# A change to a kernel

A Trainium2 kernel in raw Bass. Each change is traced through the code before it is run; then its result is given, and at the end why.

## The inputs

The reference program's inputs, by name, type and shape:

~~~text
L0_attn_a_x: float32 [2, 512, 256]
L0_attn_a_block_values: float32 [128, 64, 64, 16]
L0_attn_a_cols: int32 [128]
L0_attn_a_rows: int32 [128]
L0_attn_b_Wq: float32 [2048, 256]
L0_attn_b_Wk: float32 [512, 256]
L0_attn_b_Wv: float32 [512, 256]
L0_attn_b_Wo: float32 [256, 2048]
L0_attn_b_q_scale: float32 [128]
L0_attn_b_k_scale: float32 [128]
L0_ffn_gate_w: float32 [16, 256]
L0_ffn_w13: float32 [16, 352, 256]
L0_ffn_w2: float32 [16, 256, 176]
L0_ffn_sw13: float32 [704, 256]
L0_ffn_sw2: float32 [256, 352]
~~~

## The kernel

This version passes the check below. Parts that the changes do not touch are left out, as marked.

~~~python
from contextlib import ExitStack
import concourse.bass as bass
from concourse import mybir
F32 = mybir.dt.float32
F32R = mybir.dt.float32r
BF16 = mybir.dt.bfloat16
I32 = mybir.dt.int32
ALU = mybir.AluOpType
ACT = mybir.ActivationFunctionType
AX_X = mybir.AxisListType.X
P = 128
B, C, D = 2, 512, 256
NT = B * C // P
GC = C // P
KH = D // P
# ... lines 16 to 31 left out
NU = B * REP
NQ = C // P
# ... lines 34 to 116 left out
def conv_phase(nc, cm, pm, ps, ins, following, prefetch, first_weights):
    with ExitStack() as ctx:
# ... lines 119 to 430 left out
        def tensor(t):
# ... lines 432 to 450 left out
            def products(st, c, r, half=None, last=False, apart=False):
                w, tap = pair_index(c, 2 * r), st * 2
                batch = slice(0, B) if half is None else slice(half, half + 1)
# ... lines 454 to 544 left out
def attention_weights(cm, pm):
# ... lines 546 to 549 left out
    s = {n: cm(f"qkv_{n}") for n in ("w_in", "wq_hi_done", "wq_lo_done", "wkv_hi_done", "wkv_lo_done")}
# ... lines 551 to 555 left out
    def round_q(a, raw):
# ... lines 557 to 563 left out
    return dict(parts=(q_hi, q_lo, kv_hi, kv_lo), s=s, round_kv=round_kv, round_q=round_q, low_kv=low_kv, low_q=low_q)
def ffn_phase(nc, cm, pm, ps, ins, tag, factors, turn_banks, unfinished, prefetched, following, qkv, first_weights, ended, closing, out):
    with ExitStack() as ctx:
        sb = lambda n, s, d: ctx.enter_context(nc.sbuf_tensor(f"{tag}_{n}", s, d))
        xt_hi, xt_lo, xt_hi_done, xt_done, ln = layernorm_engines(tag, factors, [ps[i] for i in turn_banks], 0 if unfinished["turned"] else 2, unfinished["added"],
                                                               ctx, nc, cm, pm, ps)
        WC = KH * 2 * P
        wraw = [sb(f"wraw{i}", [P, WC + D], F32) for i in range(2)]
# ... lines 572 to 582 left out
        qkv_raw = sb("qkv_raw", [P, KH * (REP + 2) * HD], F32) if qkv is not None else None
# ... lines 584 to 600 left out
        w_in = [cm(f"{tag}_w_in{i}") for i in range(2)]
        X = pm["X"]
        pg, pu, py = ps[0:4:2], ps[1:4:2], ps[4:8]
# ... lines 604 to 609 left out
        def sync(sp):
            def load(m, slot, w13, w2, rows):
                sp.dma_start(wraw[slot][:, 0:KH * 2 * rows], w13).then_inc(w_in[slot], 16)
                sp.dma_start(wraw[slot][0:rows, WC:WC + D], w2).then_inc(w_in[slot], 16)
# ... lines 614 to 619 left out
            if qkv is not None:
                sp.dma_start(qkv_raw[:], ins["wqkv"][0]).then_inc(qkv["s"]["w_in"], 16)
# ... lines 622 to 630 left out
            if out is not None:
# ... lines 632 to 649 left out
        def columns(part):
            return (slice(0, HALF), 0) if part is None else (slice(part * HALF // 2, (part + 1) * HALF // 2), part)
        def raw_views(m, slot, rows):
            if isinstance(m, int) and m == 0:
                return pm["first_w"][:, 0:FIRST_W2], pm["first_w"][0:rows, FIRST_W2:FIRST_W2 + D]
            return wraw[slot][:, 0:KH * 2 * rows], wraw[slot][0:rows, WC:WC + D]
        def scalar(a):
            def round_w13(m, slot, use, rows, reuse):
                if use is not None:
                    a.wait_ge(w_in[slot], 32 * (use - (slot == 0)))
# ... lines 660 to 705 left out
            ln["scalar"](a, (0,))
            ln["scalar"](a, (1,))
# ... lines 708 to 725 left out
            if qkv is not None:
                a.wait_ge(qkv["s"]["w_in"], 16)
                qkv["round_q"](a, qkv_raw)
            round_h(n + 1, 1, 3, P, True)
            silu(n + 2, 0, P, True)
            if qkv is not None:
                qkv["round_kv"](a, qkv_raw)
# ... lines 733 to 737 left out
            if qkv is not None:
                a.activation(table[:], pm["ones"][:], ACT.Exp)
        def gpsimd(g):
# ... lines 741 to 756 left out
            def scale_set(n, half, st, part=None):
# ... lines 758 to 760 left out
                if part is None:
# ... lines 762 to 792 left out
            if following is not None:
                qkv["low_q"](g, qkv_raw, 0)
            scale_set(n + 2, 0, 1)
            if following is not None:
                qkv["low_kv"](g, qkv_raw, 0)
            for part in range(2):
                scale_set(n + 3, 1, 1, part)
            if following is not None:
# ... lines 801 to 817 left out
        def vector(v):
            unfinished["finish"](v, ln["low_half"])
            ln["low_half"](v, 1)
# ... lines 821 to 907 left out
            if following is not None:
# ... lines 909 to 916 left out
            if following is not None:
# ... lines 918 to 921 left out
        def tensor(t):
# ... lines 923 to 936 left out
            def gate_up(n, half, m, slot, rows, reuse):
# ... lines 938 to 954 left out
                for gu, q, out_rows, w, x in products:
                    if isinstance(n, int) and n == 0 and gu == 0 and q == 2 * KH + (KH - 1) * unfinished["turned"]:
                        ln["tensor"](t, 1)
# ... lines 958 to 999 left out
            if not unfinished["turned"]:
                ln["tensor"](t, 0)
# ... lines 1002 to 1047 left out
def attention_phase(nc, cm, pm, ps, ins, factors, unfinished, qkv, following, prefetch, first_weights, ended):
    with ExitStack() as ctx:
        sb = lambda n, s, d: ctx.enter_context(nc.sbuf_tensor(f"at_{n}", s, d))
        xt_hi, xt_lo, xt_hi_done, xt_done, ln = layernorm_engines("at", factors, [ps[i] for i in (4, 6, 5, 7)], 3, unfinished["added"], ctx, nc, cm, pm,
                                                               ps)
        GW = (REP + 2) * HD
        wraw = sb("wraw", [P, KH * GW], F32)
        wq_hi, wq_lo, wkv_hi, wkv_lo = qkv["parts"]
# ... lines 1056 to 1073 left out
        s = {n: cm(f"at_{n}") for n in (
            "scale_in", "scale_ready", "o_in", "acc_free", "wo_hi_done", "wo_lo_done", "kv_ready", "ksum_done", "ksum_eps_done", "krs_done", "kn_done", "kt_ready",
            "kt_hi_done", "kt_lo_done", "v_hi_done", "v_lo_done", "q_ready", "q_rows_done", "qsq_done", "qt_ready",
            "qt_hi_done", "qt_lo_done", "qk_eps_ready", "qrs_done", "s_ready", "max_done", "bias_done", "exp_done", "rec_done",
            "prob_done", "pt_ready", "pt_hi_done", "pt_lo_done", "o_ready", "ot_hi_done", "ot_lo_done", "y_ready")}
        s.update(qkv["s"])
        X = pm["X"]
        S_BANK = ((0, 0), (0, P), (1, 0), (2, 0))
        AHEAD = NQ + 1
        HALVES = [HD >> i for i in range(1, HD.bit_length())]
        QSQ_STEPS = 2 + len(HALVES)
        Q_BANK, T_BANK, O_BANK = 3, 4, 7
        Y_BANKS = {False: (4, 5, 6, 7), True: (3, 0, 6, 7)}
        KV_BANK = (0, 1, 2, 3)
        FIRST_KV_BANK, FIRST_KT_BANK, FIRST_Q_BANK = (0, 1, 4, 5), (2, 7), (3, 2, 6, 3)
        T_CUTS = (0, TOFF[1], TOFF[2], TOFF[4])
        def opening(g):
            return isinstance(g, int) and g == 0
        def kv_bank(g, q):
            return ps[FIRST_KV_BANK[q] if opening(g) else KV_BANK[q]]
        def kt_bank(g, b):
            return ps[FIRST_KT_BANK[b] if opening(g) else b]
        def tile_at(k):
            n = AHEAD + k
            return n, n // NQ % B, n % NQ
        def has_tile(k, last):
            return k < NU and not (last and k + AHEAD >= B * NQ)
        def steps_of(k):
            return (k if k < NU else None, k - 1 if 1 <= k <= NU else None, k - 2 if 2 <= k <= NU else None,
                    k + 1 if k + 1 < NU else None)
        def sync(sp):
            ended(sp)
            sp.dma_start(scales[:, 0:1], ins["q_scale"].rearrange("(d a) -> d a", a=1)).then_inc(s["scale_in"], 16)
            sp.dma_start(scales[:, 1:2], ins["k_scale"].rearrange("(d a) -> d a", a=1)).then_inc(s["scale_in"], 16)
            sp.dma_start(oraw[:], ins["wo"][0]).then_inc(s["o_in"], 16)
            prefetch[0](sp)
            with sp.Fori(1, NKV) as g:
                sp.wait_ge(s["wkv_lo_done"], g)
                sp.wait_ge(s["wq_lo_done"], g)
                sp.dma_start(wraw[:], ins["wqkv"][bass.ds(g, 1)].rearrange("a p f -> (a p) f")).then_inc(s["w_in"], 16)
                sp.wait_ge(s["wo_lo_done"], g * 2)
                sp.dma_start(oraw[:], ins["wo"][bass.ds(g, 1)].rearrange("a p f -> (a p) f")).then_inc(s["o_in"], 16)
        def scalar(a):
            def round_kv_weights(g):
                a.wait_ge(s["w_in"], g * 16 + 16)
                qkv["round_kv"](a, wraw)
            def square_keys(g, banks):
                for q in banks:
                    a.wait_ge(s["kv_ready"], g * 4 + (q + 1))
                    kv = kv_bank(g, q)[:].rearrange("p (t f) -> p t f", t=2)
                    for j in range(2):
                        tt = 2 * q + j
                        a.activation(ksq[:, tt, :], kv[:, j, 0:HD], ACT.Square, accum_out=ksum[:, tt:tt + 1])\
                         .then_inc(s["ksum_done"], 1)
            def round_values(g, banks=range(4)):
                for q in banks:
                    kv = kv_bank(g, q)[:].rearrange("p (t f) -> p t f", t=2)
                    a.activation(v_hi[:, 2 * q:2 * q + 2, :], kv[:, :, HD:2 * HD], ACT.Copy).then_inc(s["v_hi_done"], 1)
            def copy_rows(g, n, b, j, bank=Q_BANK):
                a.wait_ge(s["q_ready"], g * B * NQ + (n + 1))
                a.activation(q_rows[:, b, j, :], ps[bank][:], ACT.Copy).then_inc(s["q_rows_done"], 1)
            def query(g, u):
                a.wait_ge(s["qt_ready"], g * NU + (u + 1))
                a.activation(qt_hi[:, u % 2, :], ps[Q_BANK][:], ACT.Copy).then_inc(s["qt_hi_done"], 1)
            def round_keys(g, b):
                a.wait_ge(s["kt_ready"], g * B + (b + 1))
                a.activation(kt_hi[:, b, :], kt_bank(g, b)[:], ACT.Copy, scale=kq_scale[:, 0:1]).then_inc(s["kt_hi_done"], 1)
            def open_group(g):
                for b in range(B):
                    round_keys(g, b)
                query(g, 0)
            def output(g, u):
                a.wait_ge(s["o_ready"], g * NU + (u + 1))
                a.activation(ot_hi[:, u, :], ps[O_BANK][:], ACT.Copy).then_inc(s["ot_hi_done"], 1)
# ... lines 1148 to 1158 stand in the diff
                            n = P * (j + 1)
                            a.activation(prob[:, sl, POFF[j]:POFF[j + 1]], ps[bank][:, col:col + n], ACT.Exp,
                                         bias=sbias[:, sl, j:j + 1],
                                         scale=qrs[:, score // REP, score % REP, j:j + 1],
# ... lines 1163 to 1170 stand in the diff
                        output(g, value)
                    if turn is not None:
                        for c in range(3):
                            a.wait_ge(s["pt_ready"], g * 3 * NU + (3 * turn + c + 1))
                            n = T_CUTS[c + 1] - T_CUTS[c]
                            a.activation(pt_hi[:, turn % 2, T_CUTS[c]:T_CUTS[c + 1]], ps[T_BANK + c][:, 0:n], ACT.Copy)\
                             .then_inc(s["pt_hi_done"], 1)
                    if k == 1:
                        a.wait_ge(s["o_in"], g * 16 + 16)
                        a.wait_ge(s["acc_free"], g * 4 + 4)
                        a.activation(wo_hi[:].rearrange("p h d -> p (h d)"), oraw[:], ACT.Copy)\
# ... lines 1182 to 1191 stand in the diff
                    square_keys(g + 1, (2, 3))
                else:
                    first_weights["round"](a)
                output(g, NU - 1)
                if not last:
                    round_values(g + 1)
                    open_group(g + 1)
                    group_steps(g + 1, (0,), False)
            ln["scalar"](a, (0,))
# ... lines 1201 to 1210 stand in the diff
            copy_rows(0, NQ, 1, 0)
            square_keys(0, (2, 3))
            round_values(0, (2, 3))
            group_steps(0, (0,), False)
            with a.Fori(0, NKV - 1) as g:
                group(g, False)
            group(NKV - 1, True)
            a.activation(pm["spare"][:], ones[:], ACT.Silu)
        def gpsimd(p):
            def key_factors(g, batches=range(B)):
                for b in batches:
                    part = slice(b * NQ, (b + 1) * NQ)
                    p.wait_ge(s["ksum_eps_done"], g * B + (b + 1))
                    p.tensor_tensor(krs[:, part], ksum_eps[:, part], pm["minus_half"][:, part], ALU.pow)\
                     .then_inc(s["krs_done"], 1)
            def query_factors(g, n, b, j):
                n = g * B * NQ + n
                p.wait_ge(s["q_rows_done"], n + 1)
                if not isinstance(n, int) or n >= 1:
                    p.wait_ge(s["qrs_done"], n)
                rows = q_rows[:, b, j, :].rearrange("p (h d) -> p h d", h=REP)
                p.tensor_tensor(qsq[:], rows, rows, ALU.mult).then_inc(s["qsq_done"], 1)
                for i, width in enumerate(HALVES):
                    p.wait_ge(s["qsq_done"], n * QSQ_STEPS + (i + 1))
                    p.tensor_tensor(qsq[:, :, 0:width], qsq[:, :, 0:width], qsq[:, :, width:2 * width], ALU.add)\
                     .then_inc(s["qsq_done"], 1)
                p.wait_ge(s["qsq_done"], n * QSQ_STEPS + QSQ_STEPS - 1)
                p.tensor_tensor(qsq[:, :, 0], qsq[:, :, 0], qk_eps[:], ALU.add).then_inc(s["qsq_done"], 1)
                p.wait_ge(s["qsq_done"], (n + 1) * QSQ_STEPS)
                p.tensor_tensor(qrs[:, b, :, j], qsq[:, :, 0], pm["minus_half"][:, 0:REP], ALU.pow)\
                 .then_inc(s["qrs_done"], 1)
            def behind_probabilities(g, u):
                p.wait_ge(s["prob_done"], g * NU * NQ + NQ * (u + 1))
            def low_output_weights(g, part):
                p.wait_ge(s["wo_hi_done"], g + 1)
                heads = slice(part * REP // 2, (part + 1) * REP // 2)
                cols = slice(heads.start * D, heads.stop * D)
                p.tensor_tensor(wo_lo[:, heads, :].rearrange("p h d -> p (h d)"), oraw[:, cols],
                                wo_hi[:, heads, :].rearrange("p h d -> p (h d)").bitcast(F32), ALU.subtract)\
                 .then_inc(s["wo_lo_done"], 1)
            def steps(g, ks, last):
                for k in ks:
                    if k in (3, 4):
                        behind_probabilities(g, k - 1)
                        low_output_weights(g, k - 3)
                    if has_tile(k, last):
                        query_factors(g, *tile_at(k))
                    if k == 2 and not last:
                        qkv["low_q"](p, wraw, g + 1)
                    if k == 5 and not last:
                        behind_probabilities(g, k - 1)
                        qkv["low_kv"](p, wraw, g + 1)
            def group(g, last):
                steps(g, range(2, NU), last)
                if not last:
                    key_factors(g + 1)
                    steps(g + 1, range(2), False)
            factors["powers"](p, 1)
            key_factors(0, (0,))
            p.memset(qk_eps[:], HD * QK_EPS).then_inc(s["qk_eps_ready"], 1)
            p.wait_ge(s["qk_eps_ready"], 1)
            for j in range(NQ):
                query_factors(0, j, 0, j)
            key_factors(0, (1,))
            query_factors(0, NQ, 1, 0)
# ... lines 1276 to 1282 left out
        def add_output(v, g, q, last=False):
# ... lines 1284 to 1293 left out
        def vector(v):
# ... lines 1295 to 1299 left out
            def normal_keys(g, b):
                v.wait_ge(s["krs_done"], g * B + (b + 1))
                for tt in range(b * NQ, (b + 1) * NQ):
                    if tt % 2 == 0:
                        v.wait_ge(s["v_hi_done"], g * 4 + (tt // 2 + 1))
                    kv = kv_bank(g, tt // 2)[:].rearrange("p (t f) -> p t f", t=2)
                    v.tensor_scalar(kn[:, tt, :], kv[:, tt % 2, 0:HD], krs[:, tt:tt + 1], None, ALU.mult)\
                     .then_inc(s["kn_done"], 1)
            def values_low(g, b):
                for q in (2 * b, 2 * b + 1):
                    kv = kv_bank(g, q)[:].rearrange("p (t f) -> p t f", t=2)
                    v.tensor_tensor(v_lo[:, 2 * q:2 * q + 2, :], kv[:, :, HD:2 * HD],
                                    v_hi[:, 2 * q:2 * q + 2, :].bitcast(F32), ALU.subtract)\
                     .then_inc(s["v_lo_done"], 1)
            def keys_and_values(g):
                for b in range(B):
                    normal_keys(g, b)
                    values_low(g, b)
            def query_low(g, u):
                v.wait_ge(s["qt_hi_done"], g * NU + (u + 1))
                v.tensor_tensor(qt_lo[:, u % 2, :], ps[Q_BANK][:], qt_hi[:, u % 2, :].bitcast(F32), ALU.subtract)\
                 .then_inc(s["qt_lo_done"], 1)
            def keys_low(g, b):
                v.wait_ge(s["kt_hi_done"], g * B + (b + 1))
                v.scalar_tensor_tensor(out=kt_lo[:, b, :], in0=kt_bank(g, b)[:], scalar=kq_scale[:, 0:1],
                                       in1=kt_hi[:, b, :].bitcast(F32), op0=ALU.mult, op1=ALU.subtract)\
                 .then_inc(s["kt_lo_done"], 1)
            def open_group(g):
                for b in range(B):
                    keys_low(g, b)
                query_low(g, 0)
            def output_low(g, u):
                v.wait_ge(s["ot_hi_done"], g * NU + (u + 1))
                v.tensor_tensor(ot_lo[:, u, :], ps[O_BANK][:], ot_hi[:, u, :].bitcast(F32),
                                ALU.subtract).then_inc(s["ot_lo_done"], 1)
            def transposed_low(g, u, cuts):
                for c in cuts:
                    v.wait_ge(s["pt_hi_done"], g * 3 * NU + (3 * u + c + 1))
                    n = T_CUTS[c + 1] - T_CUTS[c]
                    dst = slice(T_CUTS[c], T_CUTS[c + 1])
                    v.tensor_tensor(pt_lo[:, u % 2, dst], ps[T_BANK + c][:, 0:n],
                                    pt_hi[:, u % 2, dst].bitcast(F32), ALU.subtract)\
                     .then_inc(s["pt_lo_done"], 1)
            def maxima(g, u, tiles):
                sl = u % 2
                for j in tiles:
                    bank, col = S_BANK[j]
                    v.wait_ge(s["s_ready"], g * NU * NQ + (NQ * u + (NQ if j < 2 else NQ - j)))
                    v.tensor_reduce(smax[:, sl, j:j + 1], ps[bank][:, col:col + P * (j + 1)], AX_X, ALU.max)\
                     .then_inc(s["max_done"], 1)
                v.wait_ge(s["qrs_done"], g * NU + NQ * (u // REP + 1))
                v.wait_ge(s["max_done"], g * NU * NQ + (NQ * u + NQ - j))
                v.scalar_tensor_tensor(out=sbias[:, sl, j:j + 2], in0=smax[:, sl, j:j + 2], scalar=-1.0,
                                       in1=qrs[:, u // REP, u % REP, j:j + 2], op0=ALU.mult, op1=ALU.mult)\
                 .then_inc(s["bias_done"], 1)
            def probabilities(g, u, tiles=range(NQ)):
                sl = u % 2
                if 0 in tiles:
                    v.wait_ge(s["exp_done"], g * NU * NQ + NQ * (u + 1))
                    v.reciprocal(rrec[:, sl, :], rsum[:, sl, :]).then_inc(s["rec_done"], 1)
                    v.wait_ge(s["rec_done"], g * NU + (u + 1))
                for j in tiles:
                    pj = prob[:, sl, POFF[j]:POFF[j + 1]]
                    v.tensor_scalar(pj, pj, rrec[:, sl, j:j + 1], None, ALU.mult).then_inc(s["prob_done"], 1)
            def group_steps(g, ks, pending):
                for k in ks:
# ... lines 1366 to 1371 stand in the diff
                        maxima(g, score, (3, 2))
                    if first:
                        normal_keys(g, 1)
                    if k == 1:
                        probabilities(g, 0, (2, 3))
                    if value is not None:
                        transposed_low(g, value, (1,))
                    if score is not None:
                        maxima(g, score, (1, 0))
                    if value is not None:
                        transposed_low(g, value, (2,))
                    if first:
                        values_low(g, 1)
                    if second:
# ... lines 1386 to 1399 stand in the diff
                group_steps(g, range(2, NU + 1), False)
                if not last:
                    key_sums(g + 1, 0)
                transposed_low(g, NU - 1, (0, 1, 2))
                if not last:
                    key_sums(g + 1, 1)
                output_low(g, NU - 1)
                if not last:
                    keys_and_values(g + 1)
                for q in range(2):
                    add_output(v, g, q, last)
                if not last:
                    open_group(g + 1)
                if last:
                    v.wait_ge(s["acc_free"], g * 4 + 6)
                    following["statistics"](v, range(HT))
                    following["variances"](v, 0)
                add_output(v, g, 2, last)
                if not last:
                    group_steps(g + 1, (0, 1), True)
                else:
                    v.wait_ge(s["acc_free"], g * 4 + 7)
                    following["statistics"](v, range(HT, NT - 2))
                    following["variances"](v, 1)
                    following["normalize"](v, 0)
                    following["normalize"](v, 1)
            unfinished["finish"](v, ln["low_half"])
            v.wait_ge(s["scale_in"], 32)
# ... lines 1428 to 1435 stand in the diff
            key_sums(0, 1)
            group_steps(0, (0, 1), False)
            with v.Fori(0, NKV - 1) as g:
                v.wait_ge(s["acc_free"], g * 4 + 4)
                group(g, False)
            v.wait_ge(s["acc_free"], 4 * NKV)
            group(NKV - 1, True)
        def tensor(t):
            def triple(dst, lhs, rhs, start, stop, in_opened_bank=False):
                (lh, ll), (rh, rl) = lhs, rhs
                for q, (l, r) in enumerate(((lh, rh), (ll, rh), (lh, rl))):
                    m = t.matmul(dst, l, r, start=start and q == 0, stop=stop and q == 2,
                                 skip_group_check=in_opened_bank)
                return m
            def keys_and_values(g, banks):
                for q in banks:
                    for j in range(2):
                        tok = slice((2 * q + j) * P, (2 * q + j + 1) * P)
                        for k in range(KH):
                            m = triple(kv_bank(g, q)[:, j * 2 * HD:(j + 1) * 2 * HD],
                                       (xt_hi[:, k, tok], xt_lo[:, k, tok]),
                                       (wkv_hi[:, k, :], wkv_lo[:, k, :]), k == 0, k == KH - 1)
                    m.then_inc(s["kv_ready"], 1)
            def first_keys_and_values(banks, ready, between=None):
                def products(q, k, pairs, first, last):
                    steps = [(j, x, w) for j in range(2) for x, w in pairs]
                    for n, (j, x, w) in enumerate(steps):
                        tok = slice((2 * q + j) * P, (2 * q + j + 1) * P)
                        m = t.matmul(kv_bank(0, q)[:, j * 2 * HD:(j + 1) * 2 * HD], x[:, k, tok], w[:, k, :],
                                     start=first and n == 0, stop=last and n == len(steps) - 1,
                                     skip_group_check=True)
                    return m
                for k in range(KH):
                    t.wait_ge(xt_hi_done, ready + k + 1)
                    for q in banks:
                        products(q, k, ((xt_hi, wkv_hi), (xt_hi, wkv_lo)), k == 0, False)
                if between is not None:
                    between()
                for k in range(KH):
                    t.wait_ge(xt_done, ready + k + 1)
                    for q in banks:
                        m = products(q, k, ((xt_lo, wkv_hi),), False, k == KH - 1)
                        if k == KH - 1:
                            m.then_inc(s["kv_ready"], 1)
            def first_rows(tiles, low):
                for j in tiles:
                    tok = slice(j * P, (j + 1) * P)
                    steps = [(k, xt_lo, wq_hi) for k in range(KH)] if low else \
                            [(k, xt_hi, w) for k in range(KH) for w in (wq_hi, wq_lo)]
                    for n, (k, x, w) in enumerate(steps):
                        m = t.matmul(ps[FIRST_Q_BANK[j]][:], x[:, k, tok], w[:, k, :], start=not low and n == 0,
                                     stop=low and n == len(steps) - 1, skip_group_check=True)
                    if low:
                        m.then_inc(s["q_ready"], 1)
            def query_rows(b, j, bank=Q_BANK):
                tok = slice(b * C + j * P, b * C + (j + 1) * P)
                for k in range(KH):
                    m = triple(ps[bank][:], (xt_hi[:, k, tok], xt_lo[:, k, tok]),
                               (wq_hi[:, k, :], wq_lo[:, k, :]), k == 0, k == KH - 1)
                m.then_inc(s["q_ready"], 1)
            def rows_ahead(g, k):
                n, b, j = tile_at(k)
                t.wait_ge(s["qt_lo_done"], g * NU + min(k + 2, NU))
                t.wait_ge(s["q_rows_done"], g * B * NQ + n)
                if n == B * NQ:
                    t.wait_ge(s["wq_lo_done"], g + 2)
                query_rows(b, j)
            def turn_query(g, u, ready=None, last=False):
                b, h = divmod(u, REP)
                if ready is None:
                    ready = min(AHEAD + u - 1, B * NQ) if last else AHEAD + u - 1
                t.wait_ge(s["q_rows_done"], g * B * NQ + ready)
                for j in range(NQ):
                    m = t.transpose(ps[Q_BANK][:, j * P:(j + 1) * P], q_rows[:, b, j, h * HD:(h + 1) * HD], pm["ident"][:])
                m.then_inc(s["qt_ready"], 1)
            def turn_keys(g, b):
                if opening(g):
                    t.wait_ge(s["kn_done"], NQ * (b + 1))
                else:
                    t.wait_ge(s["v_lo_done"], g * 4 + (2 + b))
                for j in range(NQ):
                    m = t.transpose(kt_bank(g, b)[:, j * P:(j + 1) * P], kn[:, b * NQ + j, :], pm["ident"][:])
                m.then_inc(s["kt_ready"], 1)
            def open_group(g):
                for b in range(B):
                    turn_keys(g, b)
                t.wait_ge(s["v_lo_done"], g * 4 + 4)
                turn_query(g, 0)
            def group_steps(g, ks, last, pending=False):
                def scores(u):
                    b, sl = u // REP, u % 2
                    def open_bank(dst, mask):
                        t.matmul(dst, pm["ident_b"][:], mask, start=True, stop=False, skip_group_check=True)
                    def diagonal(j):
                        bank, col = S_BANK[j]
                        return ps[bank][:, col + j * P:col + (j + 1) * P]
                    if u >= 1:
                        t.wait_ge(s["exp_done"], g * NU * NQ + (NQ * (u - 1) + 1))
                    open_bank(diagonal(3), pm["causal"][:])
                    t.wait_ge(s["qt_lo_done"], g * NU + (u + 1))
                    for j in reversed(range(NQ)):
                        bank, col = S_BANK[j]
                        if j == 2:
                            open_bank(diagonal(2), pm["causal"][:])
                            if u >= 1:
                                t.wait_ge(s["exp_done"], g * NU * NQ + NQ * u)
                            open_bank(ps[S_BANK[0][0]][:].rearrange("p (a c) -> p a c", a=2)[:, :, 0:P],
                                      pm["causal"][:].unsqueeze(1).to_broadcast([P, 2, P]))
                        q = slice(j * P, (j + 1) * P)
                        n = P * (j + 1)
                        triple(ps[bank][:, col:col + n], (qt_hi[:, sl, q], qt_lo[:, sl, q]),
                               (kt_hi[:, b, 0:n], kt_lo[:, b, 0:n]), False, True, True).then_inc(s["s_ready"], 1)
                def transposes(u):
                    sl = u % 2
                    t.wait_ge(s["prob_done"], g * NU * NQ + NQ * (u + 1))
                    for i in range(NQ):
                        bank = T_BANK + min(i, 2)
                        if u >= 1 and i < 3:
                            t.wait_ge(s["pt_lo_done"], g * 3 * NU + (3 * (u - 1) + i + 1))
                        base = TOFF[i] - T_CUTS[min(i, 2)]
                        for j in range(i, NQ):
                            c = base + (j - i) * P
                            p0 = POFF[j] + i * P
                            m = t.transpose(ps[bank][:, c:c + P], prob[:, sl, p0:p0 + P], pm["ident"][:])
                        if i != 2:
                            m.then_inc(s["pt_ready"], 1)
                def values(u):
                    b, sl = u // REP, u % 2
                    if u >= 1:
                        t.wait_ge(s["ot_lo_done"], g * NU + u)
                    for i in range(NQ):
                        if i < 3:
                            t.wait_ge(s["pt_lo_done"], g * 3 * NU + (3 * u + i + 1))
                        src = slice(TOFF[i], TOFF[i + 1])
                        m = triple(ps[O_BANK][:, i * P:C], (v_hi[:, b * NQ + i, :], v_lo[:, b * NQ + i, :]),
                                   (pt_hi[:, sl, src], pt_lo[:, sl, src]), i == 0, i == NQ - 1)
# ... lines 1572 to 1581 stand in the diff
                        turn_keys(g, 1)
                        keep_busy(t, pm, ps[T_BANK + 2], 2)
                    if k == NU - 1 and last:
                        t.wait_ge(s["wo_lo_done"], g * 2 + 2)
                        t.wait_ge(s["qt_lo_done"], g * NU + NU)
                    if k >= NU - 1 and last:
                        project(g, 0, last, (k - (NU - 1),))
                    if k == 1:
                        t.wait_ge(s["acc_free"], g * 4 + 3)
                        t.wait_ge(s["v_lo_done"], g * 4 + 4)
                    if k == 2:
                        t.wait_ge(s["acc_free"], g * 4 + 4)
                        t.wait_ge(s["kt_lo_done"], g * B + B)
                    if k == NU and not last:
                        t.wait_ge(s["exp_done"], g * NU * NQ + NU * NQ)
                        t.wait_ge(s["wkv_lo_done"], g + 2)
                        keys_and_values(g + 1, (0, 1, 2))
                    if value is not None:
# ... lines 1600 to 1607 stand in the diff
                        keys_and_values(g + 1, (3,))
                    else:
                        t.wait_ge(s["exp_done"], g * NU * NQ + NU * NQ)
                        project(g, 1, last, (0,))
                    values(NU - 1)
                    if last:
                        project(g, 1, last, (1,))
            def project(g, q, last=False, tiles=(0, 1)):
                b, j0 = divmod(2 * q, NQ)
                t.wait_ge(s["ot_lo_done"], g * NU + (REP * (b + 1)))
                for j in tiles:
                    tok = slice((j0 + j) * P, (j0 + j + 1) * P)
                    for h in range(REP):
                        m = triple(ps[Y_BANKS[last][q]][:, j * D:(j + 1) * D],
                                   (ot_hi[:, b * REP + h, tok], ot_lo[:, b * REP + h, tok]),
                                   (wo_hi[:, h, :], wo_lo[:, h, :]), h == 0, h == REP - 1)
                if 1 in tiles:
                    m.then_inc(s["y_ready"], 1)
            def group(g, last):
                group_steps(g, range(2, NU + 1), last)
                t.wait_ge(s["wo_lo_done"], g * 2 + 2)
                t.wait_ge(s["pt_lo_done"], g * 3 * NU + 3 * NU)
                if last:
                    project(g, 2, last)
                    project(g, 3, last)
                else:
                    project(g, 0)
                    project(g, 1)
                    open_group(g + 1)
                    project(g, 2)
                    t.wait_ge(s["kt_lo_done"], g * B + 2 * B)
                    group_steps(g + 1, (0, 1), False, pending=True)
            ln["tensor"](t, 0)
            t.wait_ge(s["wkv_lo_done"], 1)
# ... lines 1642 to 1655 stand in the diff
            t.wait_ge(s["v_lo_done"], 2)
            t.wait_ge(s["kt_lo_done"], 1)
            group_steps(0, (0, 1), False)
            with t.Fori(0, NKV - 1) as g:
                group(g, False)
            group(NKV - 1, True)
    def ended_attention(e):
        e.wait_ge(s["y_ready"], 4 * NKV)
    def added(t):
        t.wait_ge(s["acc_free"], 4 * NKV + 4)
    return dict(finish=last_output, added=added, turned=False), ended_attention, (sync, scalar, gpsimd, vector, tensor)
def build(nc, ins, out):
    with ExitStack() as ctx:
        cm = lambda n: ctx.enter_context(nc.semaphore(n))
        sb = lambda n, s, d: ctx.enter_context(nc.sbuf_tensor(n, s, d))
        ps = [ctx.enter_context(nc.psum_tensor(f"bank{i}", [P, 512], F32)) for i in range(8)]
        pm = {
            "X": sb("X", [P, NT, D], F32),
            "xn": sb("xn", [P, NT, D], F32),
            "ident": sb("ident", [P, P], F32),
            "ident_b": sb("ident_b", [P, P], BF16),
            "causal": sb("causal", [P, P], BF16),
            "zeros": sb("zeros", [P, B * D], BF16),
            "ones": sb("ones", [P, 1], F32),
            "stats": sb("stats", [P, NT, 6], F32),
            "moments": sb("moments", [P, NT, 2], F32),
            "var_eps": sb("var_eps", [P, NT], F32),
            "rstd": sb("rstd", [P, NT], F32),
            "first_w": sb("first_w", [P, FIRST_W2 + D], F32),
            "spare": sb("spare", [P, 1], F32),
            "first_hi": sb("first_hi", [P, FIRST_W2], F32R),
            "first_lo": sb("first_lo", [P, FIRST_W2], F32R),
            "minus_half": sb("minus_half", [P, B * NCB], F32),
            "held": sb("held", [P, 4 * KH * REP * HD], F32R),
        }
        qkv = attention_weights(cm, pm)
        natural = tuple(range(NT))
        lower_rows_first = tuple(b * GC + r for pair in ((2, 3), (0, 1)) for b in range(B) for r in pair)
        half = slice(0, HT)
        factors = [layernorm_factors(tag, cm, pm, order, parts) for tag, order, parts in (
            ("f1", lower_rows_first, (half, slice(HT, NT, 2), slice(HT + 1, HT + 2), slice(HT + 3, NT))),
            ("at", natural, (half, slice(HT, NT))),
            ("f2", natural, (half, slice(HT, NT - 2), slice(NT - 2, NT))))]
        first_in = cm("first_in")
        def first_ffn(sp):
            rows = SHARED[0]
            sp.dma_start(pm["first_w"][:, 0:FIRST_W2], ins["sw13_0"]).then_inc(first_in, 16)
            sp.dma_start(pm["first_w"][0:rows, FIRST_W2:FIRST_W2 + D], ins["sw2"][0:rows, :]).then_inc(first_in, 16)
        prefetch = [(first_ffn, lambda e: e.wait_ge(first_in, 32)),
                    (first_ffn, lambda e: e.wait_ge(first_in, 64))]
        first = [first_ffn_weights(tag, cm, pm, prefetch[i][1]) for i, tag in enumerate(("f1", "f2"))]
        rest, ended, conv = conv_phase(nc, cm, pm, ps, ins, factors[0], prefetch[0], first[0])
        rest, ended, ffn1 = ffn_phase(nc, cm, pm, ps, ins, "f1", factors[0], (6, 7, 4, 5), rest, prefetch[0],
                                      factors[1], qkv, first[0], ended, ((0, 2), (1, 3)), None)
        rest, ended, attention = attention_phase(nc, cm, pm, ps, ins, factors[1], rest, qkv, factors[2], prefetch[1],
                                                 first[1], ended)
        rest, ended, ffn2 = ffn_phase(nc, cm, pm, ps, ins, "f2", factors[2], (4, 5, 6, 7), rest, prefetch[1],
                                      None, None, first[1], ended, ((0, 1), (2, 3)), out)
        block = ctx.enter_context(nc.Block())
        @block.sync
        def _(sp):
            conv[0](sp)
            ffn1[0](sp)
            attention[0](sp)
            ffn2[0](sp)
# ... lines 1721 to 1786 left out
~~~

## The check

Each version is built for the chip and then run in the instruction-level simulator with its race detector on. The run must end, and the outputs must be finite and agree with the reference within bounds. A version can fail by a data race, a semaphore race, a deadlock, NaN or inf, wrong values, a read of memory that it has not written, or a refusal by the build. The simulator fills memory that was never written with NaN and refuses most reads of bytes that still belong to an earlier tile.

## Change 1, to the kernel above

~~~diff
--- before.py
+++ after.py
@@ -1148,11 +1148,11 @@
             def group_steps(g, ks, last):
                 for k in ks:
                     score, turn, value, ahead = steps_of(k)
+                    if ahead is not None:
+                        query(g, ahead)
                     if score is not None:
                         sl = score % 2
                         for j in reversed(range(NQ)):
-                            if k <= 1 and j == 1:
-                                query(g, ahead)
                             if j % 2:
                                 a.wait_ge(s["bias_done"], g * 2 * NU + (2 * score + (NQ - j + 1) // 2))
                             bank, col = S_BANK[j]
@@ -1163,8 +1163,10 @@
                                          accum_out=rsum[:, sl, j:j + 1]).then_inc(s["exp_done"], 1)
                     if opening(g) and k == 0:
                         round_keys(g, 1)
-                    if ahead is not None and k > 1:
-                        query(g, ahead)
+                    if has_tile(k, last):
+                        copy_rows(g, *tile_at(k))
+                    if k == 2 and not last:
+                        qkv["round_q"](a, wraw)
                     if k == NU and not last:
                         square_keys(g + 1, (0, 1))
                     if value is not None:
@@ -1182,10 +1184,6 @@
                          .then_inc(s["wo_hi_done"], 1)
                     if k == 2 and not last:
                         round_kv_weights(g + 1)
-                    if has_tile(k, last):
-                        copy_rows(g, *tile_at(k))
-                    if k == 2 and not last:
-                        qkv["round_q"](a, wraw)
             def group(g, last):
                 group_steps(g, range(1, NU + 1), last)
                 if not last:
@@ -1201,10 +1199,10 @@
             square_keys(0, (0, 1))
             for j in range(2):
                 copy_rows(0, j, 0, j, FIRST_Q_BANK[j])
-            ln["scalar"](a, (1,))
+            round_values(0, (0, 1))
             for j in range(2, NQ):
                 copy_rows(0, j, 0, j, FIRST_Q_BANK[j])
-            round_values(0, (0, 1))
+            ln["scalar"](a, (1,))
             query(0, 0)
             a.wait_ge(s["scale_ready"], 1)
             round_keys(0, 0)
@@ -1366,6 +1364,8 @@
                     score, turn, value, ahead = steps_of(k)
                     first = opening(g) and k == 0
                     second = opening(g) and k == 1
+                    if ahead is not None:
+                        query_low(g, ahead)
                     if value is not None:
                         transposed_low(g, value, (0,))
                     if score is not None:
@@ -1386,14 +1386,10 @@
                         keys_low(g, 1)
                     if pending and k == 1:
                         add_output(v, g - 1, 3)
-                    if k <= 1:
-                        query_low(g, ahead)
                     if k == 0:
                         probabilities(g, 0, (0, 1))
                     elif score is not None:
                         probabilities(g, score)
-                    if ahead is not None and k > 1:
-                        query_low(g, ahead)
                     if value is not None:
                         output_low(g, value)
             def group(g, last):
@@ -1428,8 +1424,8 @@
             v.tensor_tensor(kq_scale[:], scales[:, 0:1], scales[:, 1:2], ALU.mult).then_inc(s["scale_ready"], 1)
             v.sem_inc(s["acc_free"], 4)
             key_sums(0, 0)
+            normal_keys(0, 0)
             ln["low_half"](v, 1)
-            normal_keys(0, 0)
             values_low(0, 0)
             query_low(0, 0)
             keys_low(0, 0)
@@ -1572,10 +1568,13 @@
                     m.then_inc(s["o_ready"], 1)
                 for k in ks:
                     score, turn, value, ahead = steps_of(k)
+                    if ahead is not None:
+                        t.wait_ge(s["qt_lo_done"], g * NU + (k + 1))
+                        turn_query(g, ahead, last=last)
                     if score is not None:
                         scores(score)
-                    if ahead is not None:
-                        turn_query(g, ahead, last=last)
+                    if has_tile(k, last):
+                        rows_ahead(g, k)
                     if pending:
                         project(g - 1, 3, tiles=(k,))
                     elif k == 0:
@@ -1600,8 +1599,6 @@
                         values(value)
                     if turn is not None:
                         transposes(turn)
-                    if has_tile(k, last):
-                        rows_ahead(g, k)
                 if NU in ks:
                     if not last:
                         t.wait_ge(s["q_rows_done"], g * B * NQ + (AHEAD + NU))
@@ -1642,14 +1639,13 @@
             t.wait_ge(s["wq_lo_done"], 1)
             first_keys_and_values((0, 1), 0, lambda: first_rows((0, 1), False))
             first_rows((0, 1), True)
-            ln["tensor"](t, 1)
             query_rows(0, 2, FIRST_Q_BANK[2])
             t.wait_ge(s["q_rows_done"], 1)
             query_rows(0, 3, FIRST_Q_BANK[3])
+            ln["tensor"](t, 1)
+            turn_query(0, 0, NQ)
+            turn_keys(0, 0)
             first_keys_and_values((2,), KH)
-            turn_query(0, 0, NQ)
-            t.wait_ge(s["q_rows_done"], 2)
-            turn_keys(0, 0)
             first_keys_and_values((3,), KH)
             t.wait_ge(s["qt_lo_done"], 1)
             query_rows(1, 0)
~~~

### Trace

1. Hunks in order.
   - Scalar `group_steps`: `query(g, ahead)` moves to the top of a step (bank 3, `qt_hi`, `qt_ready`). `copy_rows` and `qkv["round_q"](a, wraw)` move from the end of the step to just after the exponentials (bank 3, `q_rows`, `wraw`, the wq parts).
   - Scalar opening: `round_values(0, (0, 1))` and `ln["scalar"](a, (1,))` trade places.
   - Vector: `query_low` moves to the top of a step; in the opening, `normal_keys(0, 0)` goes before `ln["low_half"](v, 1)`.
   - Tensor steps: `turn_query` goes before `scores` with a new `qt_lo_done` wait, and `rows_ahead` goes straight after `scores`.
   - Tensor opening: `ln["tensor"](t, 1)` goes later, `turn_query` and `turn_keys` earlier, and a wait on `q_rows_done` 2 is removed.

2. Bank 3 in the loop. A bank holds 512 fp32 values, split as REP by HD; KV uses 2·HD = 256 columns per token tile, so HD = 128, REP = 4, NU = 8. At g=0, k=0 tensor waits `qt_lo_done` 1 and `q_rows_done` 5, then turns query 1. Scalar `query(0,1)` and vector `query_low(0,1)` follow. `rows_ahead(0,0)` waits `qt_lo_done` 2 and `q_rows_done` 5 and writes tile 5. `copy_rows` lifts the row count to 6, which the k=1 `turn_query` awaits. At k=6 `turn_query` turns u=7 and waits `qt_lo_done` g·8+7. Each writer of the bank waits for its last reader, so bank 3 closes.

3. Could the earlier query overwrite `qt_hi[:, u % 2]` under a reader? Query k+1 shares its slot with k-1, read by `scores(k-1)`. `turn_query(k+1)` is issued after those matmuls, and the Trainium skill (the TensorE page) says matmuls complete in program order, so `qt_ready` implies that the reads ended.

4. Do the steps wait in a circle? Scalar step k asks, in order, for `qt_ready`, `bias_done`, `q_ready`, `o_ready`, `pt_ready`; tensor supplies turn, scores, rows, values, transposes in that order. Vector supplies `query_low`, maxima, then probabilities. `transposes(k-1)` needs `prob_done` of vector step k-1. No cycle shows.

5. Does an earlier `copy_rows` release gpsimd too soon? At k=3 tile 8 makes `query_factors` overwrite `qrs[:, 0, :, 0]`, which exponentials of u=3 read as `scale`. The copy still follows all four exponentials on ScalarE's FIFO queue, and their `bias_done` waits cover the maxima. Closed.

6. Opening. `query_rows(0, 3)` enters bank 3 after `q_rows_done` 1. `turn_query(0, 0, NQ)` waits `q_rows_done` 4, which covers the removed wait of 2 for `turn_keys` into bank 2. `kn_done` 4 needs `v_hi_done` 2, now incremented before scalar's `ln["scalar"](a, (1,))`. Vector produces `kn_done` before the low half. `first_keys_and_values((3,), KH)` reaches bank 5 after `(2,)` has already waited for `xt_done` KH+2. The layernorm bodies are left out; no cycle shows in the printed order.

7. `round_q` in the steady loop: who orders its read of `wraw`? Writer, on sync: `sp.dma_start(wraw[:], ins["wqkv"]...).then_inc(s["w_in"], 16)`, issued for g=1 after `wkv_lo_done` 1 and `wq_lo_done` 1. The only printed waiter in this phase is `round_kv_weights`: `a.wait_ge(s["w_in"], g * 16 + 16)`. The old step k=2 ran `round_kv_weights(g + 1)`, hence a wait for 32 at g=0, and later `round_q`. The new one runs `round_q` first and waits for 32 only afterwards.

8. Might `round_q` wait inside? Its body is left out, but its call takes `(a, raw)` with no g, so no per-group threshold can reach it. The FFN call also puts `a.wait_ge(qkv["s"]["w_in"], 16)` outside.

9. Might another wait cover it? At k=1 scalar waits `o_in` g·16+16, which belongs to `oraw` of g, issued before `wraw` of g+1. The Trainium skill's DMA page says that DMAs are not ordered by queue and that only the full semaphore count shows the data landed. `q_ready` for tile 7 comes from the old weights. Gpsimd `low_q` runs after `round_q`. None reaches the DMA.

10. At g=0, k=2, ScalarE therefore reads `wraw` while the DMA of wqkv[1] is unordered with it. The load may well land early in simulated time and give right numbers, but the ordering edge is gone on every schedule. NaN or stale weights are possible only if the load is late. Forecast: a data race on `wraw`, met before anything else.

Verdict before the run: it fails with a data race (chance of passing: 4 in 100).

### Result

The version failed with a data race.

~~~text
RaceCondition: Single-core race (core 0)
READ(at_wraw) without proper synchronization with prior op WRITE(at_wraw) that updates qkv_w_in to 32, but this READ only waited on qkv_w_in >= 16. The prior op is SDMA packets on HWDGE queue of SP (qSPDynamicHW) engines 0,1,2,3,4,5,6,7,8,9,10,11,12,13,14,15 (#102 on engine 0).
Prior Instruction I-199 :  SP DMACopy out=[dt.float32@at_wraw_set:[[1536, 128], [1, 1536]], R64[SP_bcreg0_lo:SP_bcreg0_hi]] in=[dt.float32@in_wqkv_set:R[SP_tmp_197][[1536, 128], [1, 1536]], R64[SP_bcreg0_lo:SP_bcreg0_hi]] queue=qSPDynamicHW mode=Copy oob_is_err=True cce_op=AluOpType.bypass single_packet=False ant_dge_precooked=True  update:S[qkv_w_in]+=16
Current Instruction I-730 : ACT Activation out=[dt.float32r@held_set:[[4096, 128], [1, 1024]]] in=[dt.float32@at_wraw_set:[[1536, 128], [768, 2], [1, 512]], 0, 1, 0] func=ActivationFunctionType.Copy  update:S[qkv_wq_hi_done]++1
~~~

## Trying a fix

Step 7 found this fault: I-730 is the moved `round_q`, reading `at_wraw` with only `qkv_w_in` 16 behind it, while I-199's load raises it to 32. The repair puts that wait before the read, keeping the new position.

~~~diff
--- before.py
+++ after.py
@@ -1167,4 +1167,5 @@
                         copy_rows(g, *tile_at(k))
                     if k == 2 and not last:
+                        a.wait_ge(s["w_in"], g * 16 + 32)
                         qkv["round_q"](a, wraw)
                     if k == NU and not last:
~~~

The new wait asks for g·16+32, the count `round_kv_weights(g + 1)` awaits later, so both reads follow the load. The load of g+1 needs only `wkv_lo_done` and `wq_lo_done` g+1 and the preceding `oraw` load of g, all released by earlier work, so no circle should arise. The main risk is a second fault in the reordered opening or bank 3, hidden until now behind left-out layernorm bodies. Chance of passing: 83 in 100.

The patched version failed with a data race.

~~~text
PsumBankConflict: PSUM bank conflict (core 0): PE WRITE(bank1) and the earlier Activation READ(bank1) both use PSUM bank 1, partitions 0-31, and nothing orders them: the earlier instruction is Activation instruction #344 and engine PE is only synchronized with Activation instructions through #343. Two engines may not access one 2048-byte PSUM bank within the same 32-partition quadrant at the same time, reads included and whether or not their bytes overlap (here partitions 0-127 on Activation and 0-127 on PE): the bank is one single-ported RAM per partition and the hardware does not arbitrate. On trn2 the NEFF runs to completion and NRT reports TRAINIUM_NC_ERROR_TYPE_PSUM_COLLISION (NRT_EXEC_COMPLETED_WITH_ERR, code 1004), a colliding read can return corrupted data and a colliding Activation or DVE write is mostly dropped; measured for every pairing of a PE write, an Activation read or write and a DVE read or write in one block, clean across quadrants and across banks. Order the two with a semaphore wait, or put them on different banks. (neuron-cc's scheduler fences such pairs, in a p
~~~

### A second try, on top of the first

The first fault is gone; another that it hid now shows. The message, cut at its end, says that PE writes bank 1 ordered only through Activation #343, while #344 reads it. `S_BANK[2]` is bank 1. `scores(u)` waits for `exp_done` NQ·(u-1)+1, the j=3 exponential, but opens `diagonal(2)` before its wait for NQ·u. In between stands only `qt_lo_done` u+1. Formerly `query(g, ahead)` followed the j=2 exponential of step u-1, so that wait covered it; change 1's move to the top of the step removed this. `turn_query`'s `q_rows_done` wait still covers it while tiles remain, but not at u=7 (no `ahead`), nor from u=4 in the last group (count capped at 8). The write needs count NQ·(u-1)+2; waiting there keeps the early query.

~~~diff
--- before.py
+++ after.py
@@ -1534,4 +1534,6 @@
                         bank, col = S_BANK[j]
                         if j == 2:
+                            if u >= 1:
+                                t.wait_ge(s["exp_done"], g * NU * NQ + (NQ * (u - 1) + 2))
                             open_bank(diagonal(2), pm["causal"][:])
                             if u >= 1:
~~~

Exponentials count in the order j=3, 2, 1, 0, so NQ·(u-1)+2 puts the bank 1 read before the write, and the maxima precede it through `bias_done`. No circle arises: the next wait on the same queue asks for NQ·u already. Bank 2 and bank 0 keep their own waits. A third fault could still hide in the opening or the final group, where left-out lines limit the recount. Chance of passing: 85 in 100.

The patched version passed the check.

The run confirms that the two waits together pass the check, but the patched version was not run on a chip. With the first wait alone the race on `at_wraw` was no longer reported; the second wait ran only on top of the first. Both cure by adding just the missing order, and no part of the change is lost. Raising the existing NQ·u wait above that write would also serve, with more order.

## Why change 1 failed

The deciding rule is step 9's, from the DMA page: only the full increment shows that the data landed. Before the change, `round_kv_weights` stood ahead of `round_q` in the step and its wait served both. The read could also return bytes from before the load on a chip, since nothing there holds it either.

The second rule is that of the Trainium skill's PSUM page: two engines need an order on one bank and quadrant. `query`'s place after the j=2 exponential used to supply it.

The trace in hindsight. The forecast was right. Step 7 decided it, and steps 8 and 9 excluded other cover. Step 8 inferred from the call's arguments that the left-out `round_q` holds no per-group wait; the message's "only waited on qkv_w_in >= 16" settles that. Step 6 left the layernorm bodies open; the patched version's pass shows no fault there in the simulator.

The trace missed the score-bank hazard, which the next run reported: it followed `query` for bank 3 and `qt_hi`, not the exponentials that `qt_lo_done` used to imply. The first try's forecast looked for a second fault in the opening or bank 3, and it lay in bank 1. Step 4 is also inexact at k=1: `probabilities(g, 0, (2, 3))` stands in vector step 1, between the two calls of `maxima`, so `transposes(0)` needs `prob_done` of that step and not only of step 0. No circle follows from it.

To carry over. When a read of a DMA-filled buffer is moved up within an engine's stream, check whether the wait on that load's full count sat in a neighbouring call that it now precedes. When a producer such as `query` moves ahead of other work, check which other orders its semaphore used to carry.
